# A change to a kernel

A Trainium2 kernel in Tile for eight cores. Each change is traced through the code before it is run; then its result is given, and at the end why.

## The inputs

From the reference program:

~~~python
kernel_name = 'mk_flamingo_gated_d1_seqx_r4_d8269b'
~~~

The reference program's inputs, by name, type and shape, before any split over the cores:

~~~text
x: bfloat16 [16, 256, 256]
ctx_1024: bfloat16 [16, 77, 256]
g_xattn: bfloat16 [1]
g_ffn: bfloat16 [1]
L0_xattn_ln_lat_w: bfloat16 [256]
L0_xattn_ln_lat_b: bfloat16 [256]
L0_xattn_ln_media_w: bfloat16 [256]
L0_xattn_ln_media_b: bfloat16 [256]
L0_xattn_Wq: bfloat16 [256, 512]
L0_xattn_Wkv: bfloat16 [256, 1024]
L0_xattn_Wo: bfloat16 [512, 256]
L0_ffn_W_fc: bfloat16 [1024, 256]
L0_ffn_b_fc: bfloat16 [1024]
L0_ffn_A_fc: bfloat16 [16, 256]
L0_ffn_B_fc: bfloat16 [1024, 16]
L0_ffn_W_proj: bfloat16 [256, 1024]
L0_ffn_b_proj: bfloat16 [256]
L0_ffn_A_proj: bfloat16 [16, 1024]
L0_ffn_B_proj: bfloat16 [256, 16]
~~~

## The kernel

This version passes the check below.

~~~python
from contextlib import ExitStack
from concourse import mybir
from concourse.libnrt import PhysicalAddress, get_dma_mask_from_physical, logical_to_physical_core_id
from concourse.masks import make_identity
F32 = mybir.dt.float32
F16 = mybir.dt.float16
BF16 = mybir.dt.bfloat16
ALU = mybir.AluOpType
AF = mybir.ActivationFunctionType
AX = mybir.AxisListType
ET = mybir.EngineType
EPS = 1e-5
MAGIC = 1536.0
ORDER = """
sx.0.0:V oa:G ag.0.0:V sx.0.1:V vv.0.0:V ag.0.1:V vv.0.1:V sc.0:V agc.0:V vvc.0:V px.0.0:G px.0.1:G xh.0.0:V
tx.0.0:P54 pc.0:G lnf:V xh.0.1:V hl:G sc.1:V ch.0:V tx.0.1:P ex.0.1:A4 tc.0:P3 agc.1:V ex.0.0:V5 ec.0.0:A3 ec.0.1:A3
qp.0.3:P5 qp.0.2:P4 vvc.1:V sx.1.0:V qp.0.1:P2 kp.0.0:P3 qm:V ag.1.0:V kp.0.1:P1 sx.1.1:V kc.0.1:P1 vv.1.0:V
kc.0.0:P3 kp.0.2:P0 pc.1:G eq.0.2:A4 eq.0.1:A2 kc.0.2:P0 eq.0.3:A5 ch.1:G ag.1.1:V px.1.0:G vv.1.1:V ek.0.2:A0 qb:G
ek.0.1:V1 xh.1.0:V kp.0.3:P5 kc.0.3:P5 ek.0.0:A3 tc.1:P4 px.1.1:G am.0.0.1:P1 ec.1.0:V4 ek.0.3:A5 xh.1.1:G
am.0.0.2:P0 qp.0.0:P2 ec.1.1:A4 vp.0.0:P3 tx.1.0:P54 mx.0.0.2:V0 tx.1.1:P eq.0.0:A2 vp.0.1:P2 mx.0.0.1:V1 ex.1.0:A5
qy:G ex.1.1:V4 ev.0.0:A3 am.0.0.3:P0 ev.0.1:A2 qa:V am.0.0.0:P1 kp.1.0:P5 kc.1.0:P5 ek.1.0:A5 qp.1.3:P4 qp.1.2:P3
eq.1.2:A3 kp.1.3:P2 mx.0.0.3:V0 mx.0.0.0:V1 qt:P5 qn:V5 sp.0.0:V am.0.1.0:P0 am.0.1.1:P1 kc.1.3:P2 mx.0.1.0:V0
sq.0.0:V qp.1.0:P5 eq.1.3:A4 qp.1.1:P4 kp.1.1:P3 ek.1.3:A2 eq.1.1:A4 sel:G eq.1.0:A5 fm.0.0:P2 kc.1.1:P3 am.1.1.3:P0
en.0.0:A2 kp.1.2:P4 kc.1.2:P4 ob:G ek.1.1:A3 qd:V ek.1.2:A4 mx.0.1.1:V1 qe:P5 mx.1.1.3:V0 tg:A am.0.1.3:P1
bs.0.0.2:P32 qs:V5 xp.0.0.2.1:A2 am.0.1.2:P0 mx.0.1.3:V1 bs.0.0.0:P54 xp.0.0.2.0:A3 am.1.0.2:P1 vp.1.2:P2 vp.0.2:P3
qi:V mx.0.1.2:V0 qj:V xp.0.0.0.0:A5 xp.0.0.0.1:A4 mx.1.0.2:V1 am.1.0.3:P0 ev.1.2:A2 ev.0.2:A3 bs.0.0.1:P54 qf:V
am.1.0.0:P1 sp.0.1:V sq.0.1:V fm.0.1:P2 xp.0.0.1.0:A5 en.0.1:A2 vp.1.1:P3 mx.1.0.3:V0 am.1.1.0:P0 mx.1.0.0:V1
bs.0.1.2:P52 xp.0.0.1.1:A4 ev.1.1:A3 am.1.0.1:P1 qq.0:V bs.0.1.0:P43 xp.0.1.2.0:A5 mx.1.1.0:V0 am.1.1.2:P0
xp.0.1.2.1:A2 pv.0.0.1:P5 mx.1.0.1:V1 bs.0.1.1:P21 mx.1.1.2:V0 xp.0.1.0.1:A3 am.1.1.1:P0 sp.1.0:V xp.0.1.0.0:A4
rc.0.0.1:V5 qq.1:G sq.1.0:V om.0.0.1:V5 mx.1.1.1:V0 xp.0.1.1.0:A2 vp.1.0:P4 fm.1.0:P5 xp.0.1.1.1:A1 pv.0.0.0:P3
qu:P2 rc.0.0.0:V3 en.1.0:A5 ev.1.0:A4 pv.0.1.1:P1 om.0.0.0:V3 pv.0.1.0:P5 qv.1:V2 fo.0.0:P4 qv.0:V2 rc.0.1.1:V1
sp.1.1:V om.0.1.1:V1 bs.1.0.0:P32 bpt:G rc.0.1.0:V5 om.0.1.0:V5 bs.1.0.2:P10 eo.0.0:A4 xp.1.0.0.0:A3 bs.1.0.1:P54
xp.1.0.0.1:A2 fo.0.1:P3 qc:V xp.1.0.1.0:A5 qw:P2 eo.0.1:V3 xp.1.0.2.0:A1 xp.1.0.2.1:A0 wo.0.1:P5 sq.1.1:V fm.1.1:P3
wo.0.0:P1 qx.0:V2 qx.1:V2 x2.0.1:V5 x2.0.0:V1 en.1.1:A3 xp.1.0.1.1:A4 bs.1.1.1:P32 pv.1.0.1:P5 s2.0.1:V
xp.1.1.1.1:A2 qz:G pv.1.0.0:P4 xp.1.1.1.0:A3 s2.0.0:V bs.1.1.2:P21 a2.0.1:V a2.0.0:V v2.0.1:V v2.0.0:V rc.1.0.1:V5
xp.1.1.2.0:A2 p2.0.1:G xp.1.1.2.1:A1 rc.1.0.0:V4 om.1.0.1:V5 p2.0.0:G bs.1.1.0:P30 xp.1.1.0.1:A0 om.1.0.0:V4
fo.1.0:P5 h2.0.1:V h2.0.0:V t2.0.0:P4 t2.0.1:P2 eo.1.0:V5 xp.1.1.0.0:A3 wo.1.0:P5 e2.0.0:V4 e2.0.1:V2 x2.1.0:V5
f1.0.1:P4 pv.1.1.1:P3 pv.1.1.0:P2 f1.0.4:P5 s2.1.0:V a2.1.0:V ge.0.1:A4 f1.0.6:P1 rs.0.0:G rc.1.1.1:V3 f1.0.0:P0
rc.1.1.0:V2 rs.0.1:G ge.0.4:A5 v2.1.0:V om.1.1.1:V3 f1.0.2:P4 f1.0.7:P5 om.1.1.0:V2 oc:G p2.1.0:G fo.1.1:P3
ge.0.0:A0 eo.1.1:V3 ge.0.2:A4 f1.0.3:P2 rs.1.0:G h2.1.0:V ge.0.3:A2 f1.0.5:P0 f2.0.1.0:P4 f2.0.1.1:P4 wo.1.1:P3
ge.0.5:A0 ge.0.7:A5 f2.0.0.0:P2 x2.1.1:V3 ge.0.6:A1 t2.1.0:P0 e2.1.0:A0 s2.1.1:V f2.0.1.2:P4 f2.0.1.3:P4 f2.0.1.4:P4
f2.0.0.1:P2 f2.0.1.5:P4 f2.0.0.2:P2 f1.1.6:P5 f2.0.1.6:P4 f2.0.1.7:P4 f1.1.2:P3 f1.1.1:P1 ge.1.6:A5 ge.1.2:A3
f1.1.4:P0 a2.1.1:V v2.1.1:V f1.1.5:P5 f2.0.0.3:P2 f2.0.0.4:P2 y.0.1:V4 rs.1.1:G f1.1.0:P3 ge.1.1:A1 ge.1.5:A5
ge.1.0:A3 f1.1.3:P4 p2.1.1:G f2.0.0.5:P2 f1.1.7:P1 f2.0.0.6:P2 h2.1.1:V ge.1.4:A0 ge.1.3:A4 t2.1.1:P5 f2.0.0.7:P2
f2.1.0.0:P3 e2.1.1:V5 f2.1.0.1:P3 y.0.0:V2 f2.1.0.2:P3 sd.0.1:G ge.1.7:A1 f2.1.0.3:P3 f1.2.3:P5 f1.2.0:P4
f2.1.0.4:P3 f1.2.2:P2 ge.2.3:A5 ge.2.0:A4 ge.2.2:A2 f2.1.0.5:P3 f1.2.1:P1 sd.0.0:G ge.2.1:A1 f1.2.5:P5 ge.2.5:A5
f2.1.0.6:P3 f2.1.0.7:P3 f1.2.4:P4 f1.2.6:P2 ge.2.4:A4 f2.1.1.0:P0 ge.2.6:A2 f1.2.7:P1 f2.1.1.1:P0 ge.2.7:A1
f2.1.1.2:P0 f2.1.1.3:P0 y.1.0:V3 f2.1.1.4:P0 f2.1.1.5:P0 f2.1.1.6:P0 f2.1.1.7:P0 sd.1.0:G y.1.1:V0 sd.1.1:G
"""
GROUPS = [[(0, 0), (0, 1)], [(1, 0)], [(1, 1)]]
def input_shard_spec():
    eight = ("core_a", "core_b", "hbm")
    return {
        "x": (eight, None, None),
        "ctx_1024": (eight, None, None),
        "L0_ffn_W_fc": (eight, None),
        "L0_ffn_b_fc": (eight,),
        "L0_ffn_B_fc": (eight, None),
        "L0_ffn_W_proj": (None, eight),
        "L0_ffn_A_proj": (None, eight),
    }
def kernel(tc, ins, outs):
    nc = tc.nc
    out = outs[0]
    groups = [list(range(8))]
    with (
        tc.sbuf_pool(name="const", bufs=1) as const,
        tc.sbuf_pool(name="work", bufs=2) as work,
        tc.sbuf_pool(name="small", bufs=4) as small,
        tc.psum_pool(name="psum", bufs=1) as psum,
        tc.manual_schedule(engines={ET.PE, ET.Activation, ET.DVE, ET.Pool}),
        ExitStack() as sends,
    ):
        def bank(k, shape, dtype):
            return psum.tile(shape, dtype, tag=f"bank{k}", name="ps")
        xin = const.tile([128, 2, 2, 256], BF16, name="xin")
        cin = const.tile([77, 2, 256], BF16, name="cin")
        lnw = const.tile([128, 4, 2], BF16, name="lnw")
        wq = const.tile([128, 2, 512], BF16, name="wq")
        wk = const.tile([128, 2, 512], BF16, name="wk")
        wv = const.tile([128, 2, 512], BF16, name="wv")
        wsl = const.tile([128, 512], BF16, name="wsl")
        bsl = const.tile([128, 3, 16], BF16, name="bsl")
        wo = const.tile([128, 4, 256], BF16, name="wo")
        afc = const.tile([16, 256], BF16, name="afc")
        apj = const.tile([16, 128], BF16, name="apj")
        bfs = const.tile([128, 1], BF16, name="bfs")
        bpj = const.tile([128, 256], BF16, name="bpj")
        gin = const.tile([128, 2], BF16, name="gin")
        def load(dst, src):
            nc.sync.dma_start(out=dst, in_=src)
        wkv = ins["L0_xattn_Wkv"].rearrange("(p c) n -> p c n", c=2)
        load(xin[:, 0], ins["x"][0].rearrange("(t p) d -> p t d", p=128))
        load(cin[:], ins["ctx_1024"].rearrange("b m d -> m b d"))
        load(wq[:], ins["L0_xattn_Wq"].rearrange("(p c) n -> p c n", c=2))
        for i, k in enumerate(("lat_w", "lat_b", "media_w", "media_b")):
            load(lnw[:, i], ins["L0_xattn_ln_" + k].rearrange("(p c) -> p c", c=2))
        load(wk[:], wkv[:, :, 0:512])
        load(xin[:, 1], ins["x"][1].rearrange("(t p) d -> p t d", p=128))
        load(wsl[:, 0:256], ins["L0_ffn_W_fc"][:, :])
        load(wsl[:, 256:512].rearrange("p (c f) -> p c f", c=2), ins["L0_ffn_W_proj"].rearrange("(c p) f -> p c f", p=128))
        load(wv[:], wkv[:, :, 512:1024])
        load(bsl[:, 0], ins["L0_ffn_B_fc"][:, :])
        load(bsl[:, 1:3], ins["L0_ffn_B_proj"].rearrange("(c p) r -> p c r", p=128))
        load(afc[:], ins["L0_ffn_A_fc"][:, :])
        load(apj[:], ins["L0_ffn_A_proj"][:, :])
        load(bfs[:], ins["L0_ffn_b_fc"][:].unsqueeze(1))
        load(wo[:], ins["L0_xattn_Wo"].rearrange("(c p) n -> p c n", p=128))
        load(gin[:, 0:1], ins["g_xattn"][:].partition_broadcast(128))
        load(gin[:, 1:2], ins["g_ffn"][:].partition_broadcast(128))
        load(bpj[:], ins["L0_ffn_b_proj"][:].partition_broadcast(128))
        pid = nc.sync.partition_id()
        zero = const.tile([128, 512], BF16, name="zero")
        nc.vector.memset(zero[:], 0.0)
        mhalf = const.tile([128, 4], F32, name="mhalf")
        nc.vector.memset(mhalf[:], -0.5)
        ones2 = const.tile([2, 128], BF16, name="ones2")
        nc.vector.memset(ones2[:], 1.0)
        warm = const.tile([128, 1], F32, name="warm")
        nc.scalar.activation(warm[:], mhalf[:, 0:1], AF.Exp)
        idb = const.tile([128, 128], BF16, name="idb")
        make_identity(nc, idb[:])
        idh = const.tile([128, 128], F16, name="idh")
        make_identity(nc, idh[:])
        ind = const.tile([128, 4], BF16, name="ind")
        sel = const.tile([128, 4, 128], BF16, name="sel")
        for k in (0, 1):
            bank(k, [128, 2, 512], F32)
        wps = bank(5, [128, 512], F32)
        for _ in range(9):
            nc.tensor.matmul(wps[:], lhsT=zero[:, 0:128], rhs=zero[:], start=True, stop=True)
        KN = (128, 128, 77)
        lnf = const.tile([128, 4, 2], F32, name="lnf")
        kvT = [const.tile([128, 2, 333], F16, name=f"kvT{b}") for b in range(2)]
        QT = [const.tile([128, 4, 256], F16, name=f"QT{b}") for b in range(2)]
        KT = [const.tile([128, 4, 333], F16, name=f"KT{b}") for b in range(2)]
        VA = [const.tile([128, 3, 8, 65], F16, name=f"VA{b}") for b in range(2)]
        NM = [[const.tile([128, 128], BF16, name=f"NM{b}{t}") for t in range(2)] for b in range(2)]
        HL = [[const.tile([128, 2, 64], BF16, name=f"HL{b}{t}") for t in range(2)] for b in range(2)]
        NMX = [[const.tile([128, 4, 2], F32, name=f"NMX{b}{t}") for t in range(2)] for b in range(2)]
        x2 = [const.tile([128, 2, 256], F32, name=f"x2_{b}") for b in range(2)]
        x2b = [const.tile([128, 2, 256], F32, name=f"x2b_{b}") for b in range(2)]
        O = [const.tile([128, 2, 8, 64], F16, name=f"O{b}") for b in range(2)]
        xT = [const.tile([128, 2, 128 * len(g)], F16, name=f"xT{i}") for i, g in enumerate(GROUPS)]
        hT = [const.tile([128, 8, 128 * len(g)], F16, name=f"hT{i}") for i, g in enumerate(GROUPS)]
        GROUP = {bt: (i, slice(k * 128, k * 128 + 128)) for i, g in enumerate(GROUPS) for k, bt in enumerate(g)}
        everyW = const.tile([128, 8, 514], F16, name="everyW")
        mineW = const.tile([128, 514], F16, name="mineW")
        q = const.tile([128, 512], F16, name="q")
        bT = const.tile([16, 3, 128], F16, name="bT")
        am8 = const.tile([128, 8, 2], F32, name="am8")
        am = const.tile([128, 2], F32, name="am")
        sc = const.tile([128, 2], F32, name="sc")
        inv = const.tile([128, 2], F32, name="inv")
        inv2 = const.tile([128, 2], F32, name="inv2")
        fin = const.tile([128, 1], F32, name="fin")
        tg = const.tile([128, 2], F32, name="tg")
        bpt = const.tile([128, 256], F32, name="bpt")
        mine = [const.tile([128, 2, 256], BF16, name=f"mine{b}") for b in range(2)]
        every = [const.tile([128, 8, 256], BF16, name=f"every{k}") for k in range(4)]
        for b in range(2):
            nc.gpsimd.memset(VA[b][:, :, :, 64:65], 1.0)
        Z = {}
        def copy(e, out, in_):
            if e == "A":
                nc.scalar.copy(out, in_)
            elif e == "G":
                nc.gpsimd.tensor_copy(out, in_)
            else:
                nc.vector.tensor_copy(out, in_)
        def put(name, key, shape, dtype):
            Z[(name, *key)] = small.tile(shape, dtype, tag=f"{name}{key}", bufs=1, name=name)
            return Z[(name, *key)]
        def bn(name, key, src):
            n = src.shape[0]
            nc.vector.bn_stats(out=put(name, key, [128, 6], F32)[:n], in_=src)
        def ag(name, dst, key, n):
            nc.vector.bn_aggr(out=put(dst, key, [128, 2], F32)[:n], in_=Z[(name, *key)][:n])
        def power(name, src, key, n):
            nc.gpsimd.tensor_tensor(out=put(name, key, [128, 1], F32)[:n], in0=Z[(src, *key)][:n], in1=mhalf[:n, 0:1], op=ALU.pow)
        def center(e, dst, src, m, r, n):
            if e == "G":
                nb = small.tile([128, 1], F32, tag="nb", bufs=8, name="nb")
                nc.gpsimd.tensor_scalar(nb[:n], m[:n, 0:1], r[:n], -1.0, op0=ALU.mult, op1=ALU.mult)
                nc.gpsimd.tensor_scalar(dst, src, r[:n], nb[:n], op0=ALU.mult, op1=ALU.add)
            else:
                nc.vector.tensor_scalar(dst, src, m[:n, 0:1], r[:n], op0=ALU.subtract, op1=ALU.mult)
        def op_lnf(e, k):
            nc.vector.tensor_copy(lnf[:], lnw[:])
        def op_sx(e, k, b, t):
            bn("sx", (b, t), xin[:, b, t])
        def op_ag(e, k, b, t):
            ag("sx", "mx", (b, t), 128)
        def op_vv(e, k, b, t):
            nc.vector.tensor_scalar(put("vx", (b, t), [128, 1], F32)[:], Z["mx", b, t][:, 1:2], 1.0 + EPS, EPS * EPS, op0=ALU.mult, op1=ALU.add)
        def op_px(e, k, b, t):
            power("rx", "vx", (b, t), 128)
        def op_xh(e, k, b, t):
            center(e, put("xh", (b, t), [128, 256], F16)[:], xin[:, b, t], Z["mx", b, t], Z["rx", b, t], 128)
        def op_tx(e, k, b, t):
            if t == 0:
                Z["tx", b] = [bank(k[c], [128, 256], F16) for c in range(2)]
            for c in range(2):
                nc.tensor.transpose(Z["tx", b][c][:, t * 128 : (t + 1) * 128], Z["xh", b, t][:, c::2], idh[:])
        def affine(e, dst, src, i, c):
            w, a = lnf[:, i, c : c + 1], lnf[:, i + 1, c : c + 1]
            if e == "A":
                nc.scalar.activation(dst, src, AF.Identity, scale=w, bias=a)
            else:
                nc.vector.tensor_scalar(dst, src, w, a, op0=ALU.mult, op1=ALU.add)
        def op_ex(e, k, b, c):
            affine(e, kvT[b][:, c, 0:256], Z["tx", b][c][:], 0, c)
        def op_sc(e, k, b):
            bn("sc", (b,), cin[:, b])
        def op_agc(e, k, b):
            ag("sc", "mc", (b,), 77)
        def op_vvc(e, k, b):
            nc.vector.tensor_scalar(put("vc", (b,), [128, 1], F32)[:77], Z["mc", b][:77, 1:2], EPS, None, op0=ALU.add)
        def op_pc(e, k, b):
            power("rc", "vc", (b,), 77)
        def op_ch(e, k, b):
            center(e, put("ch", (b,), [128, 256], F16)[:77], cin[:, b], Z["mc", b], Z["rc", b], 77)
        def op_tc(e, k, b):
            Z["tc", b] = bank(k[0], [128, 2, 128], F16)
            for c in range(2):
                nc.tensor.transpose(Z["tc", b][:, c, 0:77], Z["ch", b][:77, c::2], idh[0:77, 0:77])
        def op_ec(e, k, b, c):
            affine(e, kvT[b][:, c, 256:333], Z["tc", b][:, c, 0:77], 2, c)
        def op_sel(e, k):
            nc.gpsimd.tensor_tensor(out=ind[:], in0=idb[:, 0:8:2], in1=idb[:, 8:16:2], op=ALU.add)
            nc.gpsimd.tensor_tensor(out=ind[:], in0=ind[:], in1=idb[:, 65:73:2], op=ALU.add)
            nc.gpsimd.tensor_tensor(out=ind[:], in0=ind[:], in1=idb[:, 73:81:2], op=ALU.add)
            nc.gpsimd.tensor_copy(sel[:], ind[:].unsqueeze(2).to_broadcast([128, 4, 128]))
        def op_hl(e, k):
            for b in range(2):
                for t in range(2):
                    nc.gpsimd.memset(HL[b][t][:], 0.0)
        def op_kp(e, k, b, hp):
            ps = Z["kp", b, hp] = bank(k[0], [128, 512], F32)
            for c in range(2):
                nc.tensor.matmul(ps[:, 0:256], lhsT=wk[:, c, hp * 128 : (hp + 1) * 128], rhs=kvT[b][:, c, 0:256], start=c == 0, stop=c == 1)
        def op_kc(e, k, b, hp):
            for c in range(2):
                nc.tensor.matmul(Z["kp", b, hp][:, 256:333], lhsT=wk[:, c, hp * 128 : (hp + 1) * 128], rhs=kvT[b][:, c, 256:333], start=c == 0, stop=c == 1)
        def op_ek(e, k, b, hp):
            copy(e, KT[b][:, hp], Z["kp", b, hp][:, 0:333])
        def op_qp(e, k, b, hp):
            ps = Z["qp", b, hp] = bank(k[0], [128, 512], F32)
            for c in range(2):
                nc.tensor.matmul(ps[:, 0:256], lhsT=wq[:, c, hp * 128 : (hp + 1) * 128], rhs=kvT[b][:, c, 0:256], start=c == 0, stop=c == 1)
        def op_eq(e, k, b, hp):
            copy(e, QT[b][:, hp], Z["qp", b, hp][:, 0:256])
        def op_vp(e, k, b, kt):
            n = KN[kt]
            ps = Z["vp", b, kt] = bank(k[0], [128, 512], F32)
            for c in range(2):
                nc.tensor.matmul(ps[:n, :], lhsT=kvT[b][:, c, kt * 128 : kt * 128 + n], rhs=wv[:, c, :], start=c == 0, stop=c == 1)
        def op_ev(e, k, b, kt):
            n = KN[kt]
            copy(e, VA[b][:n, kt, :, 0:64], Z["vp", b, kt][:n, :].rearrange("p (h d) -> p h d", h=8))
        def op_am(e, k, b, qt, hp):
            ps = Z["am", b, qt, hp] = bank(k[0], [128, 2, 512], F32)
            for j in range(2):
                pp = slice(64 * j, 64 * j + 64)
                nc.tensor.matmul(ps[:, j, 0:333], lhsT=QT[b][pp, hp, qt * 128 : (qt + 1) * 128], rhs=KT[b][pp, hp, :], start=True, stop=True)
        def op_mx(e, k, b, qt, hp):
            nc.vector.tensor_reduce(NMX[b][qt][:, hp], Z["am", b, qt, hp][:, :, 0:333], axis=AX.X, op=ALU.max, negate=True)
        def nmb(b, qt):
            return NMX[b][qt][:].rearrange("p i j -> p (i j)").unsqueeze(1).to_broadcast([128, 2, 8])
        def op_sp(e, k, b, qt):
            nc.vector.tensor_copy(HL[b][qt][:, :, 0:8], nmb(b, qt))
        def op_sq(e, k, b, qt):
            nc.vector.tensor_tensor(out=HL[b][qt][:, :, 8:16], in0=nmb(b, qt), in1=HL[b][qt][:, :, 0:8], op=ALU.subtract)
        def op_fm(e, k, b, qt):
            pt = Z["fm", b, qt] = bank(k[0], [128, 128], BF16)
            nc.tensor.transpose(pt[:], HL[b][qt][:].rearrange("p a b -> p (a b)"), idb[:])
        def op_en(e, k, b, qt):
            copy(e, NM[b][qt][:], Z["fm", b, qt][:])
        def op_bs(e, k, b, qt, kt):
            n = KN[kt]
            ks = slice(kt * 128, kt * 128 + n)
            qs = slice(qt * 128, (qt + 1) * 128)
            ps = Z["bs", b, qt, kt] = [bank(k[j], [128, 4, 128], F32) for j in range(2)]
            for hp in range(4):
                for j in range(2):
                    pp = slice(64 * j, 64 * j + 64)
                    nc.tensor.matmul(ps[j][:n, hp], lhsT=KT[b][pp, hp, ks], rhs=QT[b][pp, hp, qs], start=True, stop=False)
                for j in range(2):
                    pp = slice(64 * j, 64 * j + 64)
                    nc.tensor.matmul(ps[j][:n, hp], lhsT=sel[pp, hp, 0:n], rhs=NM[b][qt][pp, :], start=False, stop=True)
        def op_xp(e, k, b, qt, kt, j):
            n = KN[kt]
            p = Z["P", b, qt, kt, j] = const.tile([128, 4, 128], F16, name=f"P{b}{qt}{kt}{j}")
            nc.scalar.activation(p[:n], Z["bs", b, qt, kt][j][:n], AF.Exp, scale=8.0)
        def op_pv(e, k, b, qt, g):
            ps = Z["pv", b, qt, g] = bank(k[0], [128, 4, 65], F32)
            for hh in range(4):
                hp, j = 2 * g + hh // 2, hh % 2
                for kt in range(3):
                    n = KN[kt]
                    nc.tensor.matmul(ps[:, hh, :], lhsT=Z["P", b, qt, kt, j][:n, hp], rhs=VA[b][:n, kt, 2 * hp + j, :], start=kt == 0, stop=kt == 2)
        def op_rc(e, k, b, qt, g):
            nc.vector.reciprocal(put("sm", (b, qt, g), [128, 4, 1], F32)[:], Z["pv", b, qt, g][:, :, 64:65])
        def op_om(e, k, b, qt, g):
            r = Z["sm", b, qt, g]
            nc.vector.tensor_tensor(out=O[b][:, qt, g * 4 : g * 4 + 4], in0=Z["pv", b, qt, g][:, :, 0:64], in1=r[:].to_broadcast([128, 4, 64]), op=ALU.mult)
        def op_fo(e, k, b, qt):
            pt = Z["fo", b, qt] = bank(k[0], [128, 4, 128], F16)
            Of = O[b][:, qt].rearrange("p h d -> p (h d)")
            for c in range(4):
                nc.tensor.transpose(pt[:, c], Of[:, c * 128 : (c + 1) * 128], idh[:])
        def op_eo(e, k, b, qt):
            copy(e, put("OT", (b, qt), [128, 4, 128], F16)[:], Z["fo", b, qt][:])
        def op_wo(e, k, b, qt):
            ps = Z["wo", b, qt] = bank(k[0], [128, 256], F32)
            for c in range(4):
                nc.tensor.matmul(ps[:], lhsT=Z["OT", b, qt][:, c], rhs=wo[:, c], start=c == 0, stop=c == 3)
        def op_x2(e, k, b, qt):
            nc.vector.scalar_tensor_tensor(out=x2[b][:, qt], in0=Z["wo", b, qt][:], scalar=tg[:, 0:1], in1=xin[:, b, qt], op0=ALU.mult, op1=ALU.add)
        def op_tg(e, k):
            nc.scalar.activation(tg[:], gin[:], AF.Tanh)
        def op_bpt(e, k):
            nc.gpsimd.tensor_scalar(bpt[:], bpj[:], tg[:, 1:2], 0.0, op0=ALU.mult, op1=ALU.add)
        def op_qm(e, k):
            nc.vector.tensor_reduce(am[:], wsl[:].rearrange("p (w f) -> p w f", w=2), axis=AX.X, op=ALU.max, apply_absolute_value=True)
        def begin(tile_list, sems):
            sends.close()
            Z["cc"] = sends.enter_context(tc.collective(replica_groups=groups, shared_outs=[t[:] for t in tile_list], sems=sems))
        def broadcast(dst, src):
            cc = Z["cc"]
            inc = cc.remote_dma_broadcast_einops(dst[:], src[:], remote_sem=cc.sems[0], repeat="R p f -> S p R f")
            cc.wait_inc(cc.sems[0], inc, acquire=[dst[:]])
        def op_oa(e, k):
            begin([am8], 1)
        def op_ob(e, k):
            begin([everyW], 1)
        def op_oc(e, k):
            begin(every, 8)
        def op_qb(e, k):
            broadcast(am8, am)
        def op_qa(e, k):
            nc.vector.tensor_reduce(put("amb", (), [128, 2], BF16)[:], am8[:].rearrange("p r w -> p w r"), axis=AX.X, op=ALU.max)
        def op_qt(e, k):
            Z["qt"] = bank(k[0], [2, 128], BF16)
            nc.tensor.transpose(Z["qt"][:], Z["amb",][:], idb[:])
        def op_qn(e, k):
            nc.vector.tensor_reduce(put("m2", (), [2, 1], F32)[:], Z["qt"][:], axis=AX.X, op=ALU.max)
        def op_qd(e, k):
            nc.vector.tensor_scalar(put("dg", (), [2, 2], BF16)[:], idb[0:2, 0:2], Z["m2",][:], None, op0=ALU.mult)
        def op_qe(e, k):
            Z["qe"] = bank(k[0], [128, 2], F32)
            nc.tensor.matmul(Z["qe"][:], lhsT=ones2[:], rhs=Z["dg",][:], start=True, stop=True)
        def op_qs(e, k):
            nc.vector.tensor_scalar(sc[:], Z["qe"][:], 1.0 / 127.0, None, op0=ALU.mult)
        def op_qi(e, k):
            nc.vector.reciprocal(inv[:], sc[:])
        def op_qj(e, k):
            nc.vector.tensor_scalar(inv2[:], inv[:], 2.0, None, op0=ALU.mult)
        def op_qq(e, k, i):
            s = slice(i * 256, (i + 1) * 256)
            (nc.gpsimd if e == "G" else nc.vector).tensor_scalar(q[:, s], wsl[:, s], inv[:, i : i + 1], MAGIC, op0=ALU.mult, op1=ALU.add)
        def op_qc(e, k):
            nc.vector.tensor_scalar(q[:], q[:], MAGIC + 127.0, MAGIC - 128.0, op0=ALU.min, op1=ALU.max)
        def op_qu(e, k):
            Z["qu"] = bank(k[0], [16, 3, 128], BF16)
            for t in range(3):
                nc.tensor.transpose(Z["qu"][:, t], bsl[:, t], idb[:])
        def op_qv(e, k, i):
            s = slice(0, 1) if i == 0 else slice(1, 3)
            nc.vector.tensor_scalar(bT[:, s], Z["qu"][:, s], inv2[0:16, i : i + 1], None, op0=ALU.mult)
        def op_qw(e, k):
            ps = Z["qw"] = bank(k[0], [128, 512], F32)
            for c in range(2):
                nc.tensor.matmul(ps[:, c * 128 : (c + 1) * 128], lhsT=afc[:, c * 128 : (c + 1) * 128], rhs=bT[:, 0], start=c == 0, stop=False)
                nc.tensor.matmul(ps[:, c * 128 : (c + 1) * 128], lhsT=q[:, c * 128 : (c + 1) * 128], rhs=idh[:], start=False, stop=False)
            nc.tensor.matmul(ps[:, 256:512], lhsT=apj[:], rhs=bT[:, 1:3].rearrange("p c o -> p (c o)"), start=False, stop=False)
            for c in range(2):
                nc.tensor.matmul(ps[:, 256 + c * 128 : 384 + c * 128], lhsT=q[:, 256 + c * 128 : 384 + c * 128], rhs=idh[:], start=False, stop=c == 1)
        def op_qf(e, k):
            nc.vector.tensor_tensor(out=fin[:], in0=sc[:, 1:2], in1=tg[:, 1:2], op=ALU.mult)
        def op_qx(e, k, i):
            s = slice(i * 256, (i + 1) * 256)
            if i == 0:
                nc.vector.tensor_scalar(mineW[:, s], Z["qw"][:, s], MAGIC, sc[:, 0:1], op0=ALU.subtract, op1=ALU.mult)
            else:
                nc.vector.tensor_scalar(mineW[:, s], Z["qw"][:, s], MAGIC, None, op0=ALU.subtract)
        def op_qy(e, k):
            copy(e, mineW[:, 512:514].bitcast(F32), bfs[:])
        def op_qz(e, k):
            broadcast(everyW, mineW)
        def op_s2(e, k, b, t):
            bn("s2", (b, t), x2[b][:, t])
        def op_a2(e, k, b, t):
            ag("s2", "m2", (b, t), 128)
        def op_v2(e, k, b, t):
            nc.vector.tensor_scalar(put("v2", (b, t), [128, 1], F32)[:], Z["m2", b, t][:, 1:2], EPS, None, op0=ALU.add)
        def op_p2(e, k, b, t):
            power("r2", "v2", (b, t), 128)
        def op_h2(e, k, b, t):
            center(e, put("h2", (b, t), [128, 256], F16)[:], x2[b][:, t], Z["m2", b, t], Z["r2", b, t], 128)
        def op_t2(e, k, b, t):
            pt = Z["t2", b, t] = bank(k[0], [128, 2, 128], F16)
            for c in range(2):
                nc.tensor.transpose(pt[:, c], Z["h2", b, t][:, c * 128 : (c + 1) * 128], idh[:])
        def op_e2(e, k, b, t):
            i, s = GROUP[b, t]
            copy(e, xT[i][:, :, s], Z["t2", b, t][:])
        def op_rs(e, k, b, t):
            nc.gpsimd.tensor_tensor(out=x2b[b][:, t], in0=x2[b][:, t], in1=bpt[:], op=ALU.add)
        def op_f1(e, k, i, t):
            n = 128 * len(GROUPS[i])
            ps = Z["f1", i, t] = bank(k[0], [128, 512], F32)
            for c in range(2):
                nc.tensor.matmul(ps[:, 0:n], lhsT=everyW[:, t, c * 128 : (c + 1) * 128], rhs=xT[i][:, c], start=c == 0, stop=c == 1)
        def op_ge(e, k, i, t):
            n = 128 * len(GROUPS[i])
            nc.scalar.activation(hT[i][:, t], Z["f1", i, t][:, 0:n], AF.Gelu, bias=everyW[:, t, 512:514].bitcast(F32))
        def op_f2(e, k, b, qt, t):
            i, s = GROUP[b, qt]
            if t == 0:
                Z["f2", b, qt] = bank(k[0], [128, 256], F32)
            nc.tensor.matmul(Z["f2", b, qt][:], lhsT=hT[i][:, t, s], rhs=everyW[:, t, 256:512], start=t == 0, stop=t == 7)
        def op_y(e, k, b, qt):
            nc.vector.scalar_tensor_tensor(out=mine[b][:, qt], in0=Z["f2", b, qt][:], scalar=fin[:, 0:1], in1=x2b[b][:, qt], op0=ALU.mult, op1=ALU.add)
        ov = out.rearrange("(r b) (t p) d -> b t p r d", b=2, p=128)
        def op_sd(e, k, b, t):
            cc = Z["cc"]
            i = 2 * b + t
            for arm in tc.SwitchCoreId([ET.Pool], n=256):
                rank = arm.logical % 8
                node = arm.node_id_4
                phys = [logical_to_physical_core_id(arm.logical - rank + r, node) for r in range(8)]
                if rank == 0:
                    cc.wait_entry_barrier(synchronizes=[every[i][:]])
                    cc.wait_inc(cc.sems[i], 7 * 8, acquire=[every[i][:]])
                else:
                    to = PhysicalAddress.from_phys(phys[0], node_id=node)
                    usable = get_dma_mask_from_physical(phys[rank], phys[0])
                    mask = sum([1 << k for k in range(16) if usable >> k & 1][:8])
                    cc.remote_dma(
                        every[i][:, rank], mine[b][:, t], remote_sem=cc.sems[i], pid=to.pnc, routing_id=to.rid,
                        dma_engine_mask=mask, local_sem=cc.sems[4 + i],
                    )
                    cc.wait_inc(cc.sems[4 + i], 8, acquire_for_writing=[mine[b][:, t]])
            with tc.If(pid == 0):
                nc.sync.dma_start(out=ov[b, t][:, 0], in_=mine[b][:, t])
                nc.sync.dma_start(out=ov[b, t][:, 1:8], in_=every[i][:, 1:8])
        ops = {k[3:]: f for k, f in locals().items() if k.startswith("op_")}
        for item in ORDER.split():
            what, where = item.split(":")
            name, *args = what.split(".")
            ops[name](where[0], [int(c) for c in where[1:]], *map(int, args))
~~~

## The check

Each version is built for the chip and then run in the instruction-level simulator with its race detector on. The run must end, and the outputs must be finite and agree with the reference within bounds. A version can fail by a data race, a semaphore race, a deadlock, NaN or inf, wrong values, a read of memory that it has not written, or a refusal by the build. The simulator fills memory that was never written with NaN and refuses most reads of bytes that still belong to an earlier tile. Tile gives a tile its slot at its first write; tiles of one tag take their slots in the order in which the code first writes them, while other ready work may be reordered; a deadlock over slots is found when the kernel is built.

## Change 1, to the kernel above

~~~diff
--- before.py
+++ after.py
@@ -12,41 +12,46 @@
 EPS = 1e-5
 MAGIC = 1536.0
 ORDER = """
-sx.0.0:V oa:G ag.0.0:V sx.0.1:V vv.0.0:V ag.0.1:V vv.0.1:V sc.0:V agc.0:V vvc.0:V px.0.0:G px.0.1:G xh.0.0:V
-tx.0.0:P54 pc.0:G lnf:V xh.0.1:V hl:G sc.1:V ch.0:V tx.0.1:P ex.0.1:A4 tc.0:P3 agc.1:V ex.0.0:V5 ec.0.0:A3 ec.0.1:A3
-qp.0.3:P5 qp.0.2:P4 vvc.1:V sx.1.0:V qp.0.1:P2 kp.0.0:P3 qm:V ag.1.0:V kp.0.1:P1 sx.1.1:V kc.0.1:P1 vv.1.0:V
-kc.0.0:P3 kp.0.2:P0 pc.1:G eq.0.2:A4 eq.0.1:A2 kc.0.2:P0 eq.0.3:A5 ch.1:G ag.1.1:V px.1.0:G vv.1.1:V ek.0.2:A0 qb:G
-ek.0.1:V1 xh.1.0:V kp.0.3:P5 kc.0.3:P5 ek.0.0:A3 tc.1:P4 px.1.1:G am.0.0.1:P1 ec.1.0:V4 ek.0.3:A5 xh.1.1:G
-am.0.0.2:P0 qp.0.0:P2 ec.1.1:A4 vp.0.0:P3 tx.1.0:P54 mx.0.0.2:V0 tx.1.1:P eq.0.0:A2 vp.0.1:P2 mx.0.0.1:V1 ex.1.0:A5
-qy:G ex.1.1:V4 ev.0.0:A3 am.0.0.3:P0 ev.0.1:A2 qa:V am.0.0.0:P1 kp.1.0:P5 kc.1.0:P5 ek.1.0:A5 qp.1.3:P4 qp.1.2:P3
-eq.1.2:A3 kp.1.3:P2 mx.0.0.3:V0 mx.0.0.0:V1 qt:P5 qn:V5 sp.0.0:V am.0.1.0:P0 am.0.1.1:P1 kc.1.3:P2 mx.0.1.0:V0
-sq.0.0:V qp.1.0:P5 eq.1.3:A4 qp.1.1:P4 kp.1.1:P3 ek.1.3:A2 eq.1.1:A4 sel:G eq.1.0:A5 fm.0.0:P2 kc.1.1:P3 am.1.1.3:P0
-en.0.0:A2 kp.1.2:P4 kc.1.2:P4 ob:G ek.1.1:A3 qd:V ek.1.2:A4 mx.0.1.1:V1 qe:P5 mx.1.1.3:V0 tg:A am.0.1.3:P1
-bs.0.0.2:P32 qs:V5 xp.0.0.2.1:A2 am.0.1.2:P0 mx.0.1.3:V1 bs.0.0.0:P54 xp.0.0.2.0:A3 am.1.0.2:P1 vp.1.2:P2 vp.0.2:P3
-qi:V mx.0.1.2:V0 qj:V xp.0.0.0.0:A5 xp.0.0.0.1:A4 mx.1.0.2:V1 am.1.0.3:P0 ev.1.2:A2 ev.0.2:A3 bs.0.0.1:P54 qf:V
-am.1.0.0:P1 sp.0.1:V sq.0.1:V fm.0.1:P2 xp.0.0.1.0:A5 en.0.1:A2 vp.1.1:P3 mx.1.0.3:V0 am.1.1.0:P0 mx.1.0.0:V1
-bs.0.1.2:P52 xp.0.0.1.1:A4 ev.1.1:A3 am.1.0.1:P1 qq.0:V bs.0.1.0:P43 xp.0.1.2.0:A5 mx.1.1.0:V0 am.1.1.2:P0
-xp.0.1.2.1:A2 pv.0.0.1:P5 mx.1.0.1:V1 bs.0.1.1:P21 mx.1.1.2:V0 xp.0.1.0.1:A3 am.1.1.1:P0 sp.1.0:V xp.0.1.0.0:A4
-rc.0.0.1:V5 qq.1:G sq.1.0:V om.0.0.1:V5 mx.1.1.1:V0 xp.0.1.1.0:A2 vp.1.0:P4 fm.1.0:P5 xp.0.1.1.1:A1 pv.0.0.0:P3
-qu:P2 rc.0.0.0:V3 en.1.0:A5 ev.1.0:A4 pv.0.1.1:P1 om.0.0.0:V3 pv.0.1.0:P5 qv.1:V2 fo.0.0:P4 qv.0:V2 rc.0.1.1:V1
-sp.1.1:V om.0.1.1:V1 bs.1.0.0:P32 bpt:G rc.0.1.0:V5 om.0.1.0:V5 bs.1.0.2:P10 eo.0.0:A4 xp.1.0.0.0:A3 bs.1.0.1:P54
-xp.1.0.0.1:A2 fo.0.1:P3 qc:V xp.1.0.1.0:A5 qw:P2 eo.0.1:V3 xp.1.0.2.0:A1 xp.1.0.2.1:A0 wo.0.1:P5 sq.1.1:V fm.1.1:P3
-wo.0.0:P1 qx.0:V2 qx.1:V2 x2.0.1:V5 x2.0.0:V1 en.1.1:A3 xp.1.0.1.1:A4 bs.1.1.1:P32 pv.1.0.1:P5 s2.0.1:V
-xp.1.1.1.1:A2 qz:G pv.1.0.0:P4 xp.1.1.1.0:A3 s2.0.0:V bs.1.1.2:P21 a2.0.1:V a2.0.0:V v2.0.1:V v2.0.0:V rc.1.0.1:V5
-xp.1.1.2.0:A2 p2.0.1:G xp.1.1.2.1:A1 rc.1.0.0:V4 om.1.0.1:V5 p2.0.0:G bs.1.1.0:P30 xp.1.1.0.1:A0 om.1.0.0:V4
-fo.1.0:P5 h2.0.1:V h2.0.0:V t2.0.0:P4 t2.0.1:P2 eo.1.0:V5 xp.1.1.0.0:A3 wo.1.0:P5 e2.0.0:V4 e2.0.1:V2 x2.1.0:V5
-f1.0.1:P4 pv.1.1.1:P3 pv.1.1.0:P2 f1.0.4:P5 s2.1.0:V a2.1.0:V ge.0.1:A4 f1.0.6:P1 rs.0.0:G rc.1.1.1:V3 f1.0.0:P0
-rc.1.1.0:V2 rs.0.1:G ge.0.4:A5 v2.1.0:V om.1.1.1:V3 f1.0.2:P4 f1.0.7:P5 om.1.1.0:V2 oc:G p2.1.0:G fo.1.1:P3
-ge.0.0:A0 eo.1.1:V3 ge.0.2:A4 f1.0.3:P2 rs.1.0:G h2.1.0:V ge.0.3:A2 f1.0.5:P0 f2.0.1.0:P4 f2.0.1.1:P4 wo.1.1:P3
-ge.0.5:A0 ge.0.7:A5 f2.0.0.0:P2 x2.1.1:V3 ge.0.6:A1 t2.1.0:P0 e2.1.0:A0 s2.1.1:V f2.0.1.2:P4 f2.0.1.3:P4 f2.0.1.4:P4
-f2.0.0.1:P2 f2.0.1.5:P4 f2.0.0.2:P2 f1.1.6:P5 f2.0.1.6:P4 f2.0.1.7:P4 f1.1.2:P3 f1.1.1:P1 ge.1.6:A5 ge.1.2:A3
-f1.1.4:P0 a2.1.1:V v2.1.1:V f1.1.5:P5 f2.0.0.3:P2 f2.0.0.4:P2 y.0.1:V4 rs.1.1:G f1.1.0:P3 ge.1.1:A1 ge.1.5:A5
-ge.1.0:A3 f1.1.3:P4 p2.1.1:G f2.0.0.5:P2 f1.1.7:P1 f2.0.0.6:P2 h2.1.1:V ge.1.4:A0 ge.1.3:A4 t2.1.1:P5 f2.0.0.7:P2
-f2.1.0.0:P3 e2.1.1:V5 f2.1.0.1:P3 y.0.0:V2 f2.1.0.2:P3 sd.0.1:G ge.1.7:A1 f2.1.0.3:P3 f1.2.3:P5 f1.2.0:P4
-f2.1.0.4:P3 f1.2.2:P2 ge.2.3:A5 ge.2.0:A4 ge.2.2:A2 f2.1.0.5:P3 f1.2.1:P1 sd.0.0:G ge.2.1:A1 f1.2.5:P5 ge.2.5:A5
-f2.1.0.6:P3 f2.1.0.7:P3 f1.2.4:P4 f1.2.6:P2 ge.2.4:A4 f2.1.1.0:P0 ge.2.6:A2 f1.2.7:P1 f2.1.1.1:P0 ge.2.7:A1
-f2.1.1.2:P0 f2.1.1.3:P0 y.1.0:V3 f2.1.1.4:P0 f2.1.1.5:P0 f2.1.1.6:P0 f2.1.1.7:P0 sd.1.0:G y.1.1:V0 sd.1.1:G
+sx.0.0:V sx.0.1:V ag.0.0:V vv.0.0:V ag.0.1:V oa:G sc.0:V vv.0.1:V agc.0:V px.0.0:G px.0.1:G sc.1:V vvc.0:V xh.0.0:V
+xh.0.1:V pc.0:G lnf:V agc.1:V sel:G tx.0.0:P54 ch.0:V tx.0.1:P tc.0:P3 ex.0.0:V5 vvc.1:V ex.0.1:A4 qp.0.2:P5
+sx.1.1:V ec.0.1:A3 ec.0.0:A3 sx.1.0:V kp.0.3:P4 ag.1.1:V ag.1.0:V qp.0.1:P2 vv.1.1:V vv.1.0:V kp.0.2:P3 kp.0.1:P1
+kc.0.2:P3 hl:G eq.0.1:A2 pc.1:G eq.0.2:A5 kc.0.1:P1 qp.0.0:P2 kp.0.0:P5 qm:V ek.0.2:A3 eq.0.0:A2 kc.0.0:P5 px.1.1:G
+qb:G ek.0.0:A5 ek.0.1:V1 kc.0.3:P4 px.1.0:G am.0.0.1:P1 xh.1.1:V ch.1:V mx.0.0.1:V1 am.0.0.2:P0 qp.0.3:P3 tc.1:P5
+xh.1.0:G ek.0.3:A4 eq.0.3:A3 vp.0.0:P2 ec.1.1:A5 tx.1.0:P41 mx.0.0.2:V0 tx.1.1:P ex.1.1:V1 ec.1.0:A5 vp.0.1:P3
+am.0.0.3:P0 am.0.0.0:P1 ev.0.0:A2 ev.0.1:A3 ex.1.0:V4 qp.1.2:P5 qa:V kp.1.3:P4 kp.1.0:P3 qp.1.3:P2 eq.1.2:A5
+mx.0.0.3:V0 qt:P5 eq.1.3:A2 mx.0.0.0:V1 qn:V5 kc.1.0:P3 sp.0.0:V am.0.1.0:P0 am.0.1.1:P1 mx.0.1.0:V0 kc.1.3:P4
+qp.1.0:P5 sq.0.0:V qp.1.1:P2 ek.1.0:A3 ek.1.3:A4 mx.0.1.1:V1 kp.1.1:P3 eq.1.0:A5 fm.0.0:P4 kc.1.1:P3 eq.1.1:A2
+en.0.0:A4 am.1.1.3:P0 kp.1.2:P5 qd:V kc.1.2:P5 ek.1.1:A3 qe:P4 am.0.1.3:P1 bs.0.0.2:P32 qy:G mx.1.1.3:V0 ek.1.2:A5
+qs:V4 mx.0.1.3:V1 am.0.1.2:P0 mx.0.1.2:V0 tg:A xp.0.0.2.0:A3 qi:V xp.0.0.2.1:A2 bs.0.0.0:P54 qf:V am.1.0.2:P1
+vp.1.2:P3 vp.0.2:P2 sp.0.1:V xp.0.0.0.0:A5 xp.0.0.0.1:A4 ob:G ev.1.2:A3 qj:V am.1.0.3:P0 sq.0.1:V bs.0.0.1:P54
+mx.1.0.2:V1 qq.0:V ev.0.2:A2 am.1.0.0:P1 mx.1.0.3:V0 xp.0.0.1.0:A5 fm.0.1:P3 mx.1.0.0:V1 vp.1.1:P2 am.1.1.0:P0
+en.0.1:A3 bs.0.1.2:P53 mx.1.1.0:V0 xp.0.0.1.1:A4 ev.1.1:A2 am.1.0.1:P1 bs.0.1.0:P42 xp.0.1.2.1:A3 am.1.1.2:P0
+xp.0.1.2.0:A5 xp.0.1.0.0:A4 mx.1.0.1:V1 xp.0.1.0.1:A2 pv.0.0.1:P3 bs.0.1.1:P51 mx.1.1.2:V0 am.1.1.1:P0 sp.1.0:V
+vp.1.0:P4 rc.0.0.1:V3 qq.1:G qc:V pv.0.0.0:P2 om.0.0.1:V3 mx.1.1.1:V0 sq.1.0:V rc.0.0.0:V2 om.0.0.0:V2 xp.0.1.1.0:A5
+xp.0.1.1.1:A1 qu:P5 pv.0.1.0:P3 sp.1.1:V rc.0.1.0:V3 sq.1.1:V bpt:G om.0.1.0:V3 ev.1.0:A4 qv.0:V5 fm.1.0:P4 qv.1:V5
+pv.0.1.1:P1 fo.0.0:P2 en.1.0:A4 rc.0.1.1:V1 om.0.1.1:V1 eo.0.0:A2 bs.1.0.1:P40 bs.1.0.0:P53 xp.1.0.1.0:A4
+bs.1.0.2:P21 fo.0.1:P4 xp.1.0.1.1:A0 xp.1.0.2.0:A2 eo.0.1:A4 xp.1.0.0.1:A3 qw:P0 wo.0.1:P4 qx.0:V0 qx.1:V0 fm.1.1:P3
+wo.0.0:P2 xp.1.0.0.0:A5 en.1.1:A3 bs.1.1.1:P53 x2.0.1:V4 xp.1.0.2.1:A1 pv.1.0.1:P4 qz:G x2.0.0:V2 s2.0.1:V
+xp.1.1.1.1:A3 s2.0.0:V xp.1.1.1.0:A5 a2.0.1:V v2.0.1:V rs.0.1:G pv.1.0.0:P2 bs.1.1.0:P31 bs.1.1.2:P50 a2.0.0:V
+p2.0.1:G rc.1.0.1:V4 v2.0.0:V rc.1.0.0:V2 om.1.0.1:V4 xp.1.1.0.1:A1 xp.1.1.2.0:A5 p2.0.0:G om.1.0.0:V2 h2.0.1:V
+fo.1.0:P4 h2.0.0:V xp.1.1.0.0:A3 eo.1.0:V4 t2.0.1:P2 t2.0.0:P1 e2.0.0:V1 wo.1.0:P5 e2.0.1:V2 x2.1.0:V5 f1.0.1:P4
+xp.1.1.2.1:A0 ge.0.1:A4 pv.1.1.0:P3 pv.1.1.1:P2 f1.0.0:P5 rc.1.1.0:V3 f1.0.2:P1 f1.0.7:P0 s2.1.0:V rc.1.1.1:V2
+ge.0.0:A5 ge.0.2:A1 om.1.1.1:V2 f1.0.4:P4 om.1.1.0:V3 ge.0.7:A0 f1.0.6:P2 fo.1.1:P5 rs.0.0:G a2.1.0:V ge.0.4:A4
+f2.0.1.0.0:P3 oc:G v2.1.0:V f1.0.3:P1 ge.0.3:A1 eo.1.1:V5 f2.0.1.0.1:P3 p2.1.0:G f1.0.5:P0 h2.1.0:V wo.1.1:P5
+f2.0.1.0.2:P3 x2.1.1:V5 s2.1.1:V ge.0.6:A2 t2.1.0:P4 f2.0.0.0.0:P2 f2.0.1.0.3:P3 a2.1.1:V f2.0.1.0.4:P3 rs.1.0:G
+v2.1.1:V f2.0.0.0.1:P2 ge.0.5:A0 f2.0.1.0.5:P3 f2.0.1.0.6:P3 e2.1.0:A4 f2.0.1.0.7:P3 f1.1.7:P5 f1.1.6:P4 rs.1.1:G
+p2.1.1:G f1.1.2:P1 ge.1.6:A4 f2.0.0.0.2:P2 ge.1.7:A5 ge.1.2:A1 f1.1.4:P0 y.0.1.0:V3 f2.0.0.0.3:P2 f2.0.0.0.4:P2
+f1.1.0:P4 h2.1.1:V f2.0.0.0.5:P2 sd.0.1.0:G f1.1.1:P5 ge.1.0:A4 f2.0.0.0.6:P2 f1.1.3:P3 ge.1.1:A5 ge.1.3:A3
+f1.1.5:P1 t2.1.1:P4 f2.0.0.0.7:P2 e2.1.1:V4 f2.1.0.0.0:P5 f2.1.0.0.1:P5 ge.1.4:A0 f2.1.0.0.2:P5 f2.1.0.0.3:P5
+y.0.0.0:V2 f1.2.3:P4 f1.2.2:P3 ge.1.5:A1 ge.2.3:A4 f2.1.0.0.4:P5 ge.2.2:A3 f1.2.1:P2 ge.2.1:A2 f1.2.0:P1
+f2.1.0.0.5:P5 f2.1.0.0.6:P5 ge.2.0:A1 f2.1.0.0.7:P5 f1.2.5:P4 f1.2.4:P3 sd.0.0.0:G y.1.0.0:V5 f1.2.7:P2 f1.2.6:P0
+sd.1.0.0:G f2.1.1.1.0:P1 ge.2.5:A4 f2.1.1.1.1:P1 f2.1.1.1.2:P1 ge.2.4:A3 f2.1.1.0.0:P4 f2.1.1.1.3:P1 ge.2.6:A0
+f2.1.1.0.1:P4 f2.1.1.0.2:P4 f2.1.1.1.4:P1 f2.1.1.0.3:P4 ge.2.7:A2 f2.1.1.1.5:P1 f2.1.1.0.4:P4 f2.1.1.1.6:P1
+f2.1.1.0.5:P4 f2.1.1.1.7:P1 f2.1.1.0.6:P4 y.1.1.1:V1 f2.1.1.0.7:P4 y.1.1.0:V4 sd.1.1.1:G sd.1.1.0:G
 """
+WHOLE = (slice(0, 256),)
+HALVES = (slice(0, 128), slice(128, 256))
+SPLIT = ((1, 1),)
 GROUPS = [[(0, 0), (0, 1)], [(1, 0)], [(1, 1)]]
 def input_shard_spec():
     eight = ("core_a", "core_b", "hbm")
@@ -156,8 +161,8 @@
         fin = const.tile([128, 1], F32, name="fin")
         tg = const.tile([128, 2], F32, name="tg")
         bpt = const.tile([128, 256], F32, name="bpt")
-        mine = [const.tile([128, 2, 256], BF16, name=f"mine{b}") for b in range(2)]
-        every = [const.tile([128, 8, 256], BF16, name=f"every{k}") for k in range(4)]
+        sizes = [c.stop - c.start for bt in GROUP for c in (HALVES if bt in SPLIT else WHOLE)]
+        every = [const.tile([128, 8, n], BF16, name=f"every{i}") for i, n in enumerate(sizes)]
         for b in range(2):
             nc.gpsimd.memset(VA[b][:, :, :, 64:65], 1.0)
         Z = {}
@@ -335,7 +340,7 @@
         def op_ob(e, k):
             begin([everyW], 1)
         def op_oc(e, k):
-            begin(every, 8)
+            begin(every, 2 * len(every))
         def op_qb(e, k):
             broadcast(am8, am)
         def op_qa(e, k):
@@ -415,36 +420,45 @@
         def op_ge(e, k, i, t):
             n = 128 * len(GROUPS[i])
             nc.scalar.activation(hT[i][:, t], Z["f1", i, t][:, 0:n], AF.Gelu, bias=everyW[:, t, 512:514].bitcast(F32))
-        def op_f2(e, k, b, qt, t):
+        PARTS = {bt: HALVES if bt in SPLIT else WHOLE for bt in GROUP}
+        PIECE = {key: i for i, key in enumerate((b, t, h) for b, t in GROUP for h in range(len(PARTS[b, t])))}
+        def op_f2(e, k, b, qt, h, t):
             i, s = GROUP[b, qt]
+            c = PARTS[b, qt][h]
             if t == 0:
-                Z["f2", b, qt] = bank(k[0], [128, 256], F32)
-            nc.tensor.matmul(Z["f2", b, qt][:], lhsT=hT[i][:, t, s], rhs=everyW[:, t, 256:512], start=t == 0, stop=t == 7)
-        def op_y(e, k, b, qt):
-            nc.vector.scalar_tensor_tensor(out=mine[b][:, qt], in0=Z["f2", b, qt][:], scalar=fin[:, 0:1], in1=x2b[b][:, qt], op0=ALU.mult, op1=ALU.add)
+                Z["f2", b, qt, h] = bank(k[0], [128, 256], F32)
+            n = c.stop - c.start
+            o = slice(256 + c.start, 256 + c.stop)
+            nc.tensor.matmul(Z["f2", b, qt, h][:, 0:n], lhsT=hT[i][:, t, s], rhs=everyW[:, t, o], start=t == 0, stop=t == 7)
+        def op_y(e, k, b, qt, h):
+            c = PARTS[b, qt][h]
+            n = c.stop - c.start
+            nc.vector.scalar_tensor_tensor(
+                out=every[PIECE[b, qt, h]][:, 0], in0=Z["f2", b, qt, h][:, 0:n], scalar=fin[:, 0:1], in1=x2b[b][:, qt, c], op0=ALU.mult, op1=ALU.add
+            )
         ov = out.rearrange("(r b) (t p) d -> b t p r d", b=2, p=128)
-        def op_sd(e, k, b, t):
+        def op_sd(e, k, b, t, h):
             cc = Z["cc"]
-            i = 2 * b + t
+            i = PIECE[b, t, h]
+            buf = every[i]
             for arm in tc.SwitchCoreId([ET.Pool], n=256):
                 rank = arm.logical % 8
                 node = arm.node_id_4
                 phys = [logical_to_physical_core_id(arm.logical - rank + r, node) for r in range(8)]
                 if rank == 0:
-                    cc.wait_entry_barrier(synchronizes=[every[i][:]])
-                    cc.wait_inc(cc.sems[i], 7 * 8, acquire=[every[i][:]])
+                    cc.wait_entry_barrier(synchronizes=[buf[:, 1:8]])
+                    cc.wait_inc(cc.sems[i], 7 * 8, acquire=[buf[:, 1:8]])
                 else:
                     to = PhysicalAddress.from_phys(phys[0], node_id=node)
                     usable = get_dma_mask_from_physical(phys[rank], phys[0])
                     mask = sum([1 << k for k in range(16) if usable >> k & 1][:8])
                     cc.remote_dma(
-                        every[i][:, rank], mine[b][:, t], remote_sem=cc.sems[i], pid=to.pnc, routing_id=to.rid,
-                        dma_engine_mask=mask, local_sem=cc.sems[4 + i],
+                        buf[:, rank], buf[:, 0], remote_sem=cc.sems[i], pid=to.pnc, routing_id=to.rid,
+                        dma_engine_mask=mask, local_sem=cc.sems[len(every) + i],
                     )
-                    cc.wait_inc(cc.sems[4 + i], 8, acquire_for_writing=[mine[b][:, t]])
+                    cc.wait_inc(cc.sems[len(every) + i], 8, acquire_for_writing=[buf[:, 0]])
             with tc.If(pid == 0):
-                nc.sync.dma_start(out=ov[b, t][:, 0], in_=mine[b][:, t])
-                nc.sync.dma_start(out=ov[b, t][:, 1:8], in_=every[i][:, 1:8])
+                nc.sync.dma_start(out=ov[b, t][:, :, PARTS[b, t][h]], in_=buf[:])
         ops = {k[3:]: f for k, f in locals().items() if k.startswith("op_")}
         for item in ORDER.split():
             what, where = item.split(":")
~~~

### Trace

**1. The diff, hunk by hunk.**
- `ORDER`: the whole issue list is rewritten. Bank numbers move, `sel:G` and `rs.0.1:G` come earlier, `ch.1` goes from Pool to DVE, and `f2`, `y` and `sd` gain an index h.
- Constants `WHOLE`, `HALVES`, `SPLIT` are new.
- `mine` is removed. `every` becomes one tile per piece, with widths from `sizes`.
- `op_oc` asks for `2 * len(every)` semaphores.
- `op_f2` and `op_y` work per piece, and `y` writes `every[...][:, 0]`.
- `op_sd` sends from slot 0, waits on slots 1:8, and stores all eight slots with one DMA.

**2. Names, shapes and space.** `GROUP` is built just before `everyW`, ahead of `sizes`. Its key order is (0,0), (0,1), (1,0), (1,1). Only (1,1) is in `SPLIT`, so `sizes` is [256, 256, 256, 128, 128] and `every` has five tiles. `PIECE` gives 0, 1, 2, then (1,1,0)→3 and (1,1,1)→4, the same enumeration. Bytes per partition are 3·4096 + 2·2048 = 16384, equal to the old four tiles, and the 2048 bytes of `mine` go away. `PARTS` is defined before the dispatch loop runs. Argument counts agree: `f2.1.1.1.7` gives b, qt, h, t, and `y.1.1.0` and `sd.1.1.1` give b, t, h.

**3. Can the banks deadlock or be read by the wrong owner?** Each `bank{k}` tag has one slot, so the reader of the old tile should precede the writer of the next. Tags 0 and 1 are two banks wide, the other four one: eight in all.
- Bank 5, start: `tx.0.0`, `ex.0.0`, `qp.0.2`, `eq.0.2`, `kp.0.0`, `kc.0.0`, `ek.0.0`, `tc.1`, both `ec.1`, `qp.1.2`, `eq.1.2`, `qt`, `qn`, `qp.1.0`.
- Bank 5, middle: `bs.0.1.1:P51`, `xp.0.1.1.0`, `qu`, `qv.0`, `qv.1`, `bs.1.0.0:P53`, `xp.1.0.0.0`, `bs.1.1.1:P53`.
- Bank 5, end: `wo.1.1`, `x2.1.1`, `f1.1.7`, `ge.1.7`, `f1.1.1`, `ge.1.1`, `f2.1.0.0.0`, `y.1.0.0`.
- Bank 4: `tx.1.0:P41` follows `ek.0.3:A4`; the late run is `t2.1.1`, `e2.1.1`, `f1.2.3`, `ge.2.3`, `f1.2.5`, `ge.2.5`, `f2.1.1.0.0`.
- Bank 1: `tx.1.0` follows `mx.0.0.1:V1`, and `ex.1.1:V1` precedes `am.0.0.0:P1`. At the end `ge.2.0:A1` precedes `f2.1.1.1.0:P1`.
- Bank 3: `om.1.1.0:V3` precedes `f2.0.1.0.0:P3`, and `y.0.1.0:V3` precedes `f1.1.3:P3`.
- Bank 2: `ge.0.6:A2` precedes `f2.0.0.0.0:P2`, and `y.0.0.0:V2` precedes `f1.2.1:P2`.
- Bank 0: `xp.1.0.1.1:A0`, `qw:P0`, both `qx`, `bs.1.1.2:P50`, `xp.1.1.2.1:A0`, `f1.0.7:P0`.

Every handover has its last reader listed first, so the waits point backwards in the list and cannot form a cycle.

**4. Does any moved operation read before its producer?**
- `sel:G` reads only `idb`, written in the prologue. `hl:G` precedes `sp.0.0`.
- `ch.1:V` follows `pc.1`, which follows `vvc.1`. `xh.1.0:G` follows `px.1.0`, and its Pool operands are all in SBUF.
- `sp.0.1` follows `mx.0.1.0`, `.1`, `.3` and `.2`. `sp.1.0` and `sp.1.1` likewise follow four maxima each.
- `pv.1.0.1` follows `xp.1.0.2.1` and all three `ev.1`. `pv.1.1.0` follows `xp.1.1.2.1`.
- `qc` follows `qq.0` and `qq.1`; `qw` follows `qc` and both `qv`; `qz` follows `qy` and both `qx`.
- `rs.0.1` follows `bpt` and `x2.0.1`.

For `f2`, group 0 issues `ge.0.5` immediately before `f2.0.1.0.5`, with `ge.0.6` and `ge.0.7` already past. Group 1 issues `ge.1.5` before `f2.1.0.0.5`. Group 2 issues `ge.2.4` before `f2.1.1.1.4` and `ge.2.7` before `f2.1.1.1.7`. No read precedes its write.

**5. Are the collectives opened in the right order?** `Z["cc"]` is replaced by `oa`, `ob` and `oc`. `qb` lies between `oa` and `ob`, `qz` between `ob` and `oc`, and every `sd` after `oc`. The first compute write to an `every` tile, `y.0.1.0`, is also after `oc`.

**6. Does the split of `f2` keep its accumulation apart?** Half 0 uses `everyW` columns 256:384, half 1 columns 384:512, both with eight matmuls over hT[2]. By the Trainium skill's PSUM page a `first_mm` clears the bits of the whole 2 KiB bank on the quadrants it writes. The two open groups interleave, so sharing a bank would lose sums. They hold P1 and P4, so neither clears the other. `y.1.1.1` reads bank 1 while TensorE finishes bank 4, so no collision arises. Operand widths in `y` are 128 each, with `x2b[b][:, qt, c]` cut alike.

**7. Can the shared buffer race with its own source slot?** On ranks 1 to 7, `y` writes slot 0 locally and `remote_dma` reads `buf[:, 0]` and lands in rank 0's `buf[:, rank]`. No sender names slot 0 as destination, so rank 0's local write there is disjoint from the arrivals. The sender does not rewrite slot 0 afterwards, and it still waits for `local_sem` to reach 8. Rank 0's barrier and wait now name `buf[:, 1:8]`, exactly the slots written remotely.

**8. Do the semaphore indices collide?** Receive uses 0..4; local uses `len(every) + i`, 5..9; ten are requested. A leftover 4 would have made piece 0's local semaphore the receive one of piece 4, but the diff replaces both uses. Each sender's mask keeps at most eight engines, and seven senders meet `7 * 8`. The mask rule is unchanged. Each index is used by one `sd`.

**9. Is the single store ordered after both kinds of writer?** `in_=buf[:]` covers slot 0, written by DVE in `y`, and slots 1:8, acquired by Pool's `wait_inc`. Both are declared accesses on that tile, so the SP DMA takes waits on both. `tc.If(pid == 0)` keeps other ranks from storing their unwritten slots 1:8. The destination `ov[b, t][:, :, c]` is [128, 8, n], matching the tile; for (1,1) the two DMAs cover disjoint columns.

**10. Can Pool's waits block a peer?** Before `sd.0.1.0`, Pool has already issued `p2.1.1` and all `rs`. After it only other sends follow, in the same order on every core. Rank 0 waits for peers that do not wait on its receives, so no cycle forms.

**11. Forecast.** No fault was found. The riskiest new access is the local `y` write into a tile that is also a `shared_outs` buffer, followed by the whole-tile store. It is closed by `acquire=[buf[:, 1:8]]` together with the tracked write of `buf[:, 0]`. What remains is whether the collective's builder accepts local writes and partial barriers there; those lines are not printed. The forecast is a pass.

Verdict before the run: it passes the check (chance of passing: 80 in 100).

### Result

The version passed the check.

## Why change 1 passed

A near version deadlocked:

~~~text
concourse.bass_interp.DeadlockException: Deadlock detected!
Tile every_223 (needed by I-1055, InstRemoteDMABroadcastHostgenTriggerAnt from kernel.py::332) is waiting for a slot of tag 'every' (without tag= or offset=, a tile's tag is its name) of pool 'const' (bufs=1); all of that tag's slots are held by every_222.
Tile every_224 (needed by I-1055, InstRemoteDMABroadcastHostgenTriggerAnt from kernel.py::332) is waiting for a slot of tag 'every' (without tag= or offset=, a tile's tag is its name) of pool 'const' (bufs=1); all of that tag's slots are held by every_222.
[cut]
~~~

From that version to this one:

~~~diff
--- before.py
+++ after.py
@@ -162,5 +162,6 @@
         tg = const.tile([128, 2], F32, name="tg")
         bpt = const.tile([128, 256], F32, name="bpt")
-        every = [const.tile([128, 8, c.stop - c.start], BF16, name="every") for bt in GROUP for c in (HALVES if bt in SPLIT else WHOLE)]
+        sizes = [c.stop - c.start for bt in GROUP for c in (HALVES if bt in SPLIT else WHOLE)]
+        every = [const.tile([128, 8, n], BF16, name=f"every{i}") for i, n in enumerate(sizes)]
         for b in range(2):
             nc.gpsimd.memset(VA[b][:, :, :, 64:65], 1.0)
~~~

The rule, from the message, is that a tile without `tag=` or `offset=` takes its name as its tag, and pool `const` has `bufs=1`. `begin(every, 2 * len(every))` hands all five pieces to one collective as `shared_outs`, so all five must hold slots together. This version gives each its own name, `name=f"every{i}"`: tags every0 to every4, one slot each, none waiting for another. In total they take 3·4096 + 2·2048 = 16384 bytes per partition, the same as the four old tiles. The old kernel was protected likewise, by `name=f"every{k}"`.

The near version differs in those lines only. There `name="every"` put five tiles under one tag with one slot. Its message shows every_223 and every_224 waiting for tag 'every', whose slot every_222 holds, while I-1055, a remote broadcast instruction, needs them. Counted from the diffs' line numbers, line 332 of the near version is the `tc.collective(...)` line of `begin`; that the instruction needs the tiles because of `shared_outs` there is likely, though the message does not say so. No holder could release first, so the slots could never be given.

The reuse of slot 0 as a send buffer also holds: peers write only `buf[:, rank]` with rank 1 to 7, and the store of `buf[:]` waits for `y` and, through `acquire=[buf[:, 1:8]]`, for the 56 counts of the seven sends.

The trace in hindsight. Steps 6 to 9 rightly closed the bank, slot-0 and semaphore risks, though the pass also turned on the tile names. The place the near version broke was passed over: step 2 counts "five tiles" and bytes but never reads `name=f"every{i}"` as a tag, and step 3 checks one-slot tags only for `bank{k}`. Step 10's "Rank 0 waits for peers" is false for `wait_inc`: by default it executes nothing and holds no engine; later accesses to `buf[:, 1:8]`, here the store, wait for 56. Its conclusion stands. Step 7's "it still waits for `local_sem` to reach 8" is false for the same reason: `acquire_for_writing=` holds only later writes of slot 0, of which there are none, so that count is waited for only at the end of the kernel. Step 9's "acquired by Pool's `wait_inc`" likewise names a wait that Pool does not execute; the store itself waits, as that step concludes. Step 11 left open whether the builder accepts local writes and a barrier over part of a shared buffer; the run settles that for the checker, not the chip. Other counts hold: 16384 bytes, ten semaphores, eight banks.

To carry over. When a change builds a list of tiles in a `bufs=1` pool that one collective takes together, check that each tile's name or tag is distinct, since a tile without `tag=` or `offset=` shares slots by its name.
